# A change to a kernel

A Trainium2 kernel in raw Bass. Each change is traced through the code before it is run; then its result is given, and at the end why.

## The inputs

From the reference program:

~~~python
kernel_name = 'mk_vit_tower_d2_tok_img4096_r4_d197e6'
~~~

The reference program's inputs, by name, type and shape:

~~~text
x: float32 [32, 64, 64, 2]
L0_tok_A_abslog: float32 [64, 64]
L0_tok_A_phase: float32 [64, 64]
L0_attn_Wq: float32 [1024, 1024]
L0_attn_Wk: float32 [1024, 1024]
L0_attn_Wv: float32 [1024, 1024]
L0_attn_Wo: float32 [1024, 1024]
L0_ffn_w_idx: int32 [1024, 1024]
L0_ffn_absmax: float32 [16384]
L0_ffn_bias: float32 [1024]
L1_attn_W_in: float32 [4096, 1024]
L1_attn_conv_w: float32 [2048, 4]
L1_attn_conv_b: float32 [2048]
L1_attn_Wx: float32 [96, 2048]
L1_attn_dt_ln_w: float32 [64]
L1_attn_b_ln_w: float32 [16]
L1_attn_c_ln_w: float32 [16]
L1_attn_Wdt: float32 [2048, 64]
L1_attn_dt_bias: float32 [2048]
L1_attn_A: float32 [2048, 16]
L1_attn_D_param: float32 [2048]
L1_attn_W_out: float32 [1024, 2048]
L1_ffn_W_base: float32 [1024, 1024]
L1_ffn_b_base: float32 [1024]
L1_ffn_W_router: float32 [8, 1024]
L1_ffn_A: float32 [8, 16, 1024]
L1_ffn_B: float32 [8, 1024, 16]
~~~

## The kernel

This version passes the check below. Parts that the changes do not touch are left out, as marked.

~~~python
from contextlib import ExitStack
import numpy as np
import concourse.bass as bass
from concourse import mybir
F32 = mybir.dt.float32
F32R = mybir.dt.float32r
BF16 = mybir.dt.bfloat16
I32 = mybir.dt.int32
ALU = mybir.AluOpType
ACT = mybir.ActivationFunctionType
AXX = mybir.AxisListType.X
P = 128
NSEQ, S, E = 32, 64, 1024
NMODE = 64
KC = E // P
NB = 8
NBLK = NSEQ // NB
T = NB * S
DI = 2048
DC = DI // P
NST, RDT, TAPS = 16, 64, 4
# ... lines 22 to 29 left out
QKV0, WO0, FFN0, WIN0, GATE0, WOUT0, LA0, LB0, BASE0, NSTRIP = 0, 24, 32, 40, 56, 72, 88, 89, 90, 98
RAW = 2
SPL = 4
AHEAD = 3
# ... lines 34 to 42 left out
CCOL = {}
def constants():
    cols, at = [], 0
# ... lines 46 to 125 left out
class Own:
    def __init__(self, eng, sem, start=0):
        self.eng, self.sem, self.start, self.n = eng, sem, start, 0
    def link(self, ins):
        self.n += 1
        ins.then_inc(self.sem, 1)
        self.eng.wait_ge(self.sem, self.start + self.n)
def tower(nc, ins, out, nblk=NBLK, stop=9):
    with ExitStack() as ctx:
        def sem(name):
            return ctx.enter_context(nc.semaphore(name))
        def sb(name, shape, dt=F32, c=ctx):
            return c.enter_context(nc.sbuf_tensor("sb_" + name, shape, dt))
# ... lines 139 to 147 left out
        bias = sb("bias", [P, KC, 2])
        lnw = sb("lnw", [P, 1])
        def C(name, a=0, n=None):
            c0, w = CCOL[name]
            return cst[:, c0 + a:c0 + (w if n is None else a + n)]
        with ExitStack() as c:
# ... lines 154 to 173 left out
            with ExitStack() as c2:
                low = sb("low", [P, 2, FG, 4, 32], F32, c2)
                low_im = sb("low_im", [P, FG, 4, 32], F32, c2)
                high_ = sb("high", [P, 2, 2, FG, NBLK, KC, NB], F32, c2)
        xs = sb("xs", [P, T])
        hs = xs
        with ExitStack() as c:
            cb_lo = sb("cb_lo", [P, 2, NB, 4, S], F32, c)
# ... lines 182 to 186 left out
        with ExitStack() as c:
            ah = sb("ah", [P, KC, T], F32R, c)
            al = sb("al", [P, KC, T], F32R, c)
            xc = sb("xc", [P, KC, T], F32, c)
            xh = sb("xh", [P, KC, T], F32R, c)
            xl = sb("xl", [P, KC, T], F32R, c)
            rstd = sb("rstd", [P, T], F32, c)
            rcos = sb("rcos", [P, NB, S], F32, c)
            rsin = sb("rsin", [P, NB, S], F32, c)
            with ExitStack() as c2:
                qc = sb("qc", [P, T], F32, c2)
                qs = sb("qs", [P, T], F32, c2)
                kc = sb("kc", [P, T], F32, c2)
                ks = sb("ks", [P, T], F32, c2)
                vf = sb("vf", [P, T], F32, c2)
                vT = sb("vT", [P, T], F32, c2)
                sm = sb("sm", [P, NB, S], F32, c2)
                pT = sb("pT", [P, T], F32, c2)
                ao = sb("ao", [P, NB, S], F32, c2)
                smx = sb("smx", [P, 2, NB], F32, c2)
            with ExitStack() as c2:
# ... lines 208 to 214 stand in the diff
            w16 = sb("w16", [P, T // P, P], F32, c)
            hwh = sb("hwh", [P, T], F32R, c)
            hwl = sb("hwl", [P, T], F32R, c)
        with ExitStack() as c:
            sb("over_lb", [P, 4, T], F32, c)
            cv = sb("cv", [P, 2, NB, S], F32, c)
# ... lines 221 to 223 left out
        with ExitStack() as c:
            cb_hi = sb("cb_hi", [P, 2, NB, 4, S], F32, c)
            dgB = sb("dgB", [P, XT, NQ, 2, 4, 32], F32, c)
            dA = sb("dA", [P, RING, NB, 4, S], F32, c)
            wst = sb("wst", [P, RING, NB, 4, S], F32, c)
# ... lines 229 to 240 left out
        psg = ctx.enter_context(nc.psum_tensor("psg", [P, 4, 512], F32))
        psx = ctx.enter_context(nc.psum_tensor("psx", [P, 4, 512], F32))
# ... lines 243 to 264 left out
        s_upd = sem("s_upd")
        s_mean, s_xc, s_sq, s_squ = sem("s_mean"), sem("s_xc"), sem("s_sq"), sem("s_squ")
        s_r0, s_xh, s_xl = sem("s_r0"), sem("s_xh"), sem("s_xl")
# ... lines 268 to 285 left out
        s_own = {n: sem(f"s_own_{n}") for n in ("norm", "soft", "conv", "scale", "prm", "sp", "y", "route")}
# ... lines 287 to 295 left out
        s_hs = sem("s_hs")
        s_rout, s_w16, s_wTm, s_wT, s_hw, s_hwh, s_hwl = (sem(n) for n in (
            "s_rout", "s_w16", "s_wTm", "s_wT", "s_hw", "s_hwh", "s_hwl"))
# ... lines 299 to 310 stand in the diff
        def block_in(b, k):
            return u[:, k, :] if b else hT[:, 0, k, :, :].rearrange("p b s -> p (b s)")
        def slot(b, i):
# ... lines 314 to 329 left out
        def _(sp):
# ... lines 331 to 358 left out
            def strips(b, i0, n4, src, s0):
                with loop(sp, n4) as jj:
                    for q in range(4):
                        i = i0 + q
                        sp.wait_ge(s_wl, b * NSTRIP + jj * 4 + (i - RAW) + 1 + CR_WL)
# ... lines 364 to 370 left out
            for b in range(nblk):
# ... lines 372 to 382 left out
                if stop >= 4:
                    strips(b, WIN0, 4, ins["w"], WIN0 - KC)
                    sp.wait_ge(s_upd, b * UPDS + 16 + CR_UPD)
# ... lines 386 to 428 left out
                done = {1: 0, 2: 8, 3: 16, 4: 24, 5: 32}[min(stop, 5)]
                if stop >= 5 and b == nblk - 1:
                    for m in range(0, KC, 2):
                        sp.wait_ge(s_upd, b * UPDS + 24 + m + 2 + CR_UPD)
                        sp.dma_start(out[b, :, m:m + 2, :], h[:, m:m + 2, :]).then_inc(s_out, 16)
                else:
                    if stop >= 2:
                        sp.wait_ge(s_upd, b * UPDS + done + CR_UPD)
# ... lines 437 to 441 left out
        def _(pool):
            pool.sem_inc(s_out, 16)
            def split(b, i0, jj=0):
                i = b * NSTRIP + jj * 4 + i0
                pool.wait_ge(s_wh, i + 1)
                pool.tensor_tensor(rest(b, i0), raw[:, i0 % RAW, :, :],
                                   high(b, i0).bitcast(F32), ALU.subtract).then_inc(s_wl, 1)
# ... lines 449 to 486 left out
        def _(act):
# ... lines 488 to 490 left out
            def converted(i):
# ... lines 492 to 495 left out
                A(dqf[:, q, :, :], dqi[:, q, :, :], ACT.Copy).then_inc(s_dqf, 1)
# ... lines 497 to 499 left out
            def masks(i):
# ... lines 501 to 506 left out
                for j in range(BY_ACT[i]):
# ... lines 508 to 510 left out
                    A(away[:, at % 2, :, :], dqf[:, q, :, :], ACT.Abs, bias=C("minus", BY_DVE[i] + j, 1)).then_inc(s_away, 1)
# ... lines 512 to 514 left out
                    A(mka[:, at % RING_ACT, :, :], away[:, at % 2, :, :], ACT.Relu, bias=C("one"), scale=-1.0).then_inc(s_mka, 1)
            def copies(g):
                for n in range(4 * g, 4 * g + 4):
                    act.wait_ge(s_filt, n + 1)
                    A(hT[:, :, :, :, 2 * n:2 * n + 2].rearrange("p b k c e -> p (b k c) e"),
                      psg[:, n % 4, :].rearrange("p (e x) -> p x e", e=2), ACT.Copy).then_inc(s_hT, 1)
# ... lines 521 to 523 left out
            A(tab[:, 0, :, :], tab[:, 0, :, :], ACT.Sin, bias=0.0).then_inc(s_tabA, 1)
            masks(2)
            act.wait_ge(s_tab, TAB_SIN[1])
            A(tab[:, 1, :, :], tab[:, 1, :, :], ACT.Sin, bias=0.0).then_inc(s_tabA, 1)
            masks(3)
            act.wait_ge(s_tab, TAB_SIN[2])
            A(tabs[:, :, :, :], tabs[:, :, :, :], ACT.Sin, bias=0.0).then_inc(s_tabA, 1)
# ... lines 531 to 533 left out
            A(etab[:, :, :], etab[:, :, :], ACT.Exp).then_inc(s_tabA, 1)
            A(etabs[:, :, :], etabs[:, :, :], ACT.Exp).then_inc(s_tabA, 1)
            A(gco[:, 2, :], mode[:, 0, :], ACT.Exp).then_inc(s_tabA, 1)
# ... lines 537 to 543 left out
            def split(b, i0, jj=0):
                act.wait_ge(s_raw[i0 % RAW], 16 * (b * (NSTRIP // RAW) + strip_use(i0, jj, RAW) + 1))
                if b or i0 >= SPL:
                    act.wait_ge(s_strip, strip_done(b, jj * 4 + (i0 - SPL)))
# ... lines 548 to 557 stand in the diff
                act.wait_ge(s_var, 4 * b + L + 1)
                own = Own(act, s_act, b * U_ACT + min(L, 3) + L // 3)
                own.link(A(tA[:, :], psx[:, 1, :], ACT.Ln, bias=C("eps_ln")))
                A(tB[:, :], tA[:, :], ACT.Exp, scale=-0.5).then_inc(s_r0, 1)
            def mean_copy(b):
                act.wait_ge(s_fm, b + 1)
                A(tA[:, :], psx[:, 0, :], ACT.Copy).then_inc(s_fmc, 1)
            U_ACT = 4 + 1
            act.wait_ge(s_cst, 16 * 6)
            for b in range(nblk):
                act.preload_act_table_set(LN_EXP)
                if stop >= 2:
                    if b == 0:
                        mean_copy(0)
                    for i in range(AHEAD if b else 2):
                        split(b, i)
                    norm(b, 0)
                    if b == 0:
                        split(b, 2)
                    for j in range(KC + 1):
                        if j >= 1:
                            act.wait_ge(s_ein, b * KC + j)
                            A(sm[:, :, :], sm[:, :, :], ACT.Exp, scale=0.125).then_inc(s_exp, 1)
                        if j < KC:
                            split(b, 3 * j + 3)
                        if j >= 1:
# ... lines 584 to 586 left out
                            A(pT[:, :], psg[:, 3, :], ACT.Copy).then_inc(s_ptc, 1)
                        if j < KC:
                            split(b, 3 * j + 4)
                        if j >= 1:
# ... lines 591 to 593 left out
                            A(ah[:, j - 1, :], ao[:, :, :].rearrange("p b s -> p (b s)"), ACT.Copy).then_inc(s_ah, 1)
                        if j < KC:
                            split(b, 3 * j + 5)
# ... lines 597 to 599 left out
                            A(vf[:, :], psg[:, 2, :], ACT.Copy).then_inc(s_v, 1)
                    with loop(act, 2) as jj:
                        for q in range(4):
                            if stop >= 3:
                                split(b, WO0 + AHEAD + q, jj)
                            elif q < 1:
                                pass
                    if stop == 2:
                        for i in range(WO0 + AHEAD, FFN0):
                            split(b, i)
                if stop >= 3:
                    norm(b, 1)
                    if stop >= 4:
                        with loop(act, 2) as jj:
                            for q in range(4):
                                split(b, FFN0 + AHEAD + q, jj)
                    else:
                        for i in range(FFN0 + AHEAD, WIN0):
                            split(b, i)
                if stop >= 4:
# ... lines 620 to 629 stand in the diff
                              bias=conv[:, bass.ds(m, 1), TAPS:TAPS + 1].rearrange("p o t -> p (o t)")).then_inc(s_u, 1)
                    def soft(m):
                        x = psg[:, 2, :]
                        dt_bias = conv[:, m, TAPS + 1:TAPS + 2]
# ... lines 634 to 636 left out
                        A(spt[:, 0, :], x, ACT.Abs, bias=dt_bias).then_inc(s_sp, 1)
                        A(dlt[:, m % 2, :], x, ACT.Relu, bias=dt_bias).then_inc(s_sp, 1)
                        act.wait_ge(s_sp, at + 2)
                        A(x, spt[:, 0, :], ACT.Exp, scale=-1.0).then_inc(s_sp, 1)
                        act.wait_ge(s_sp, at + 3)
                        A(spt[:, 1, :], x, ACT.Identity, bias=C("one")).then_inc(s_sp1, 1)
                        act.wait_ge(s_sp1, b * DC + m + 1)
                        A(spt[:, 0, :], spt[:, 1, :], ACT.Ln).then_inc(s_sp2, 1)
                    def settled(m):
                        act.wait_ge(s_dlt, b * DC + m + 1 + CR_DLT)
                        A(dlt[:, m % 2, :], psg[:, 2, :], ACT.Copy).then_inc(s_dlc, 1)
                    def transposed(m):
# ... lines 649 to 651 left out
                        A(duT[:, m % 2, :], psg[:, 3, :], ACT.Copy).then_inc(s_duT, 1)
                    def diagonal(m):
                        if b * DC + m >= 2:
                            act.wait_ge(s_fin, b * DC + m - 1)
                        A(dgD[:, m % 2, :], C("fold"), ACT.Copy, scale=conv[:, m, TAPS + 2:TAPS + 3]).then_inc(s_dgD, 1)
                    def summed(m):
                        act.wait_ge(s_fin, b * DC + m + 1)
                        A(u[:, m, :], psg[:, 2, :], ACT.Copy).then_inc(s_yc, 1)
# ... lines 660 to 666 left out
                    def decay(m, k):
# ... lines 668 to 670 left out
                        for n in range(4):
                            ins_ = A(dA[:, (m * NQ + k) % RING, :, n, 1:S], dlt[:, m % 2, :].rearrange("p (b s) -> p b s", b=NB)[:, :, 1:S],
                                     ACT.Exp, scale=a_sb[:, m * NST + 4 * k + n:m * NST + 4 * k + n + 1])
                        ins_.then_inc(s_dA, 1)
                    def prm_square():
                        act.wait_ge(s_prm, 2 * b + 1)
                        A(sq[0:PRM, 0, :], psx[0:PRM, 0, :], ACT.Square).then_inc(s_prms, 1)
                    def prm_root():
                        act.wait_ge(s_prm, 2 * b + 2)
                        own = Own(act, s_act, b * U_ACT + 3)
                        own.link(A(sq[0:PRM, 1, :], psx[0:PRM, 1, :], ACT.Ln, bias=C("eps_rms")[0:PRM, :]))
                        A(sq[0:PRM, 1, :], sq[0:PRM, 1, :], ACT.Exp, scale=-0.5).then_inc(s_prmA, 1)
                    def c_store():
                        act.wait_ge(s_xs, b + 1)
                        for k in range(NQ):
                            act.dma_start(c_rows[b, k, 0].rearrange("(b n s) -> n b s", b=NB, n=4),
                                          xs[RDT + NST + 4 * k:RDT + NST + 4 * k + 4, :].rearrange("p (b s) -> p b s", b=NB)
                                          ).then_inc(s_crow, 16)
                    def c_spread(k):
                        act.wait_ge(s_crow, 16 * NQ * (b + 1))
                        act.wait_ge(s_hst, 16 * b + 16)
                        act.dma_start((cb_lo, cb_hi)[k // 2][:, k % 2, :, :, :].rearrange("p b n s -> p (b n s)"),
                                      c_rows[b, k].to_broadcast([P, NB * 4 * S])).then_inc(s_cb, 16)
                    def gate(m, x):
                        act.wait_ge(s_gr, b * DC + m + 1)
                        act.wait_ge(s_gst[m % 2], b * 16 * (DC // 2) + m // 2 * 16 + 16)
                        A(gt[:, m % 2, :], x, ACT.Silu).then_inc(s_gt, 1)
                        act.wait_ge(s_gt, b * DC + m + 1 + CR_GT)
# ... lines 699 to 706 stand in the diff
                        if m == 2:
                            act.preload_act_table_set(LN_EXP)
                            prm_root()
                        if m == 4:
# ... lines 711 to 756 left out
                    def y_high(ms):
                        for m in ms:
                            act.wait_ge((s_y, s_yo)[m % 2], b * (DC // 2) + m // 2 + 1)
                            A(yh[:, m, :], u[:, m, :], ACT.Copy).then_inc(s_yh, 1)
# ... lines 761 to 764 left out
                    split(b, WOUT0 + AHEAD)
# ... lines 766 to 768 left out
                    for i in range(WOUT0 + AHEAD + 1, BASE0 + 2 if stop >= 5 else LA0):
                        split(b, i)
                if stop >= 5:
                    norm(b, 3)
# ... lines 773 to 779 stand in the diff
                    act.wait_ge(s_hw, b + 1)
                    A(hwh[:, :], wT[:, :], ACT.Copy).then_inc(s_hwh, 1)
                    if b + 1 < nblk:
                        mean_copy(b + 1)
                    for i in range(BASE0 + 5, NSTRIP):
                        split(b, i)
        @block.tensor
        def _(pe):
            mm = pe.matmul
            pe.wait_ge(s_mode, 80)
            pe.wait_ge(s_diag, 16)
            def dequant(i):
# ... lines 792 to 794 left out
                def codes(n, mask, first, last):
                    for part in range(PART0[n], PART0[n + 1]):
                        for r in range(2):
                            ins_ = mm(psx[64 * r:64 * r + 64, q, :], dg[:, part, :].bitcast(BF16), mask[:, r, :],
# ... lines 799 to 828 left out
            def strip(b, i0, jj, bank, X, Xl, start=True, stop_=True, k0=0, between=None):
                pe.wait_ge(s_wl, b * NSTRIP + jj * 4 + i0 + 1 + CR_WL)
                s_ = slot(b, i0)
                n = 0
                for w_, x_ in ((wh, X), (wl, X), (wh, Xl)):
                    for k in range(KC):
# ... lines 835 to 839 left out
                        if n == 2 * KC and isinstance(jj, int) and i0 + 4 * jj == NSTRIP - 1:
                            ins_.then_inc(s_xfree, 1)
                return ins_.then_inc(s_strip, 1)
            def normed(b, L):
                return (lambda k: pe.wait_ge(s_xh, b * LNU + L * KC + k + 1),
                        lambda k: pe.wait_ge(s_xl, b * LNU + L * KC + k + 1))
# ... lines 846 to 849 left out
            def stat(b, L, k):
                if k % 4 == 3:
                    pe.wait_ge(s_sq, b * LNU + L * KC + k + 1)
                    over_tiles(1, lambda n: C("over32"), lambda n: sq[:, n, :], k - 3).then_inc(s_squ, 1)
            def variance(b, L):
                pe.wait_ge(s_sqc, 4 * b + L + 1)
                mm(psx[:, 1, :], C("mean"), tA[:, :], start=True, stop=True).then_inc(s_var, 1)
            def pair_of(b, i0, banks, X, Xl, ready):
                def highs(k):
                    ready[0](k)
                    for s in range(2):
                        for n, w_ in enumerate((wh, wl)):
                            mm(psg[:, banks[s], :], w_[:, slot(b, i0 + s), k, :], X[:, k, :], start=(k == 0 and n == 0), stop=False)
                def lows(s, ks):
                    for k in ks:
                        ready[1](k)
                        ins_ = mm(psg[:, banks[s], :], wh[:, slot(b, i0 + s), k, :], Xl[:, k, :], start=False, stop=(k == KC - 1))
# ... lines 867 to 880 left out
            def first_mean(b):
# ... lines 882 to 885 left out
                for k in (0, 4):
                    ins_ = over_tiles(0, lambda n: C("over32"), lambda n: block_in(b, n), k)
                ins_.then_inc(s_fm, 1)
            def mean_fold(b):
# ... lines 890 to 899 stand in the diff
                for m in range(2, KC):
                    upd(b, 8 * p + m - 3)
                    strip(b, i0 + m % 4, m // 4, m % 4, X, Xl)
# ... lines 903 to 906 left out
            for b in range(nblk):
                if stop >= 2:
# ... lines 909 to 911 left out
                    def turned(j):
                        pe.wait_ge(s_prob, b * KC + j)
                        for t in range(4):
                            ins_ = pe.transpose(psg[:, 3, t * P:(t + 1) * P],
                                                sm[:, 2 * t:2 * t + 2, :].rearrange("p b s -> p (b s)"), C("ident"))
                        ins_.then_inc(s_ptm, 1)
# ... lines 918 to 931 stand in the diff
                        if j >= 1:
                            pe.wait_ge(s_ao, b * KC + j)
# ... lines 934 to 941 stand in the diff
                    def values(j):
                        pe.wait_ge(s_vT, b * KC + j + 1)
                        for t in range(T // P):
                            ins_ = pe.transpose(psg[:, 2, t * P:(t + 1) * P], vT[:, t * P:(t + 1) * P], C("ident"))
# ... lines 946 to 948 left out
                    strip_pair(b, 0, (0, 1), xh, xl, normed(b, 0), 0)
                    strip(b, 2, 0, 2, xh, xl)
                    pe.wait_ge(s_qk, b * 16 + 1)
                    strip(b, 3, 0, 0, xh, xl)
                    logits(0)
                    values(0)
                    for j in range(1, KC):
                        if j >= 2:
                            pe.wait_ge(s_qk, b * 16 + 2 * j - 1)
                            strip(b, 3 * j, 0, 0, xh, xl)
# ... lines 959 to 961 left out
                        strip(b, 3 * j + 1, 0, 1, xh, xl)
# ... lines 963 to 967 left out
                        strip(b, 3 * j + 2, 0, 2, xh, xl, between=None if j >= 2 else lambda: weighted(1))
# ... lines 969 to 987 left out
                if stop >= 4:
# ... lines 989 to 1011 left out
                    def logarithm(m):
                        pe.wait_ge(s_own["sp"], b * 2 * DC + 2 * m + 2)
# ... lines 1014 to 1025 left out
                    def drives(m, g):
# ... lines 1027 to 1030 left out
                        for e in range(2):
                            i = 2 * j + e
                            for c in range(2):
                                for r in range(2):
                                    r0 = 64 * r
# ... lines 1036 to 1039 left out
                    def sums(m, k, half):
# ... lines 1041 to 1050 left out
                        for c in range(2):
                            for r in range(2):
                                r0 = 64 * r
# ... lines 1054 to 1057 left out
                        if last:
                            pe.wait_ge(s_dgD, b * DC + m + 1)
                            for c in range(2):
                                for r in range(2):
                                    r0 = 64 * r
# ... lines 1063 to 1098 left out
                    def prm_means():
                        pe.wait_ge(s_prms, b + 1)
                        mm(psx[0:PRM, 1, :], C("rms", 0, PRM)[0:PRM, :], sq[0:PRM, 0, :], start=True, stop=True).then_inc(s_prm, 1)
# ... lines 1102 to 1162 left out
                if stop >= 5:
# ... lines 1164 to 1167 left out
                    for k in range(KC):
                        pe.wait_ge(s_xh, b * LNU + 3 * KC + k + 1)
# ... lines 1170 to 1177 left out
                    for k in range(KC):
                        pe.wait_ge(s_xl, b * LNU + 3 * KC + k + 1)
# ... lines 1180 to 1219 left out
        def _(v):
            tt, ts, stt = v.tensor_tensor, v.tensor_scalar, v.scalar_tensor_tensor
# ... lines 1222 to 1226 left out
            v.sem_inc(s_upd, CR_UPD)
# ... lines 1228 to 1234 left out
            def masks(i):
# ... lines 1236 to 1239 left out
                for j in range(BY_DVE[i]):
# ... lines 1241 to 1243 left out
                    ts(mkd[:, at % RING_DVE, :, :], dqf[:, q, :, :], C("code", j, 1), None, ALU.is_equal).then_inc(s_mkd, 1)
            def weights(i):
# ... lines 1246 to 1250 left out
                tt(dqw[:, q, :], psx[:, q, :], dqa[:, q, :], ALU.mult).then_inc(s_dq, 1)
# ... lines 1252 to 1329 left out
            for e in range(2):
# ... lines 1331 to 1333 left out
                own.link(tt(coef[:, e, :, :], coef[:, e, :, :], x, ALU.add))
            masks(7)
            def powers(g):
# ... lines 1337 to 1339 left out
                def low_of(e):
                    return (tabs[:, e, a:z, 0:4].unsqueeze(3).to_broadcast([P, FG, 4, 32]),
                            tab[:, e, a:z, :].unsqueeze(2).to_broadcast([P, FG, 4, 32]))
                for e in range(2):
                    for blk in range(NBLK):
                        tt(high_[:, g % 2, e, :, blk, :, :],
                           coef[:, e, a:z, blk * NB:(blk + 1) * NB].unsqueeze(2).to_broadcast([P, FG, KC, NB]),
                           tabs[:, e, a:z, 4:12].unsqueeze(3).to_broadcast([P, FG, KC, NB]), ALU.mult)
# ... lines 1348 to 1351 left out
                tt(low[:, g % 2, :, :, :], low[:, g % 2, :, :, :], low_im[:, :, :, :], ALU.add).then_inc(s_px, 1)
# ... lines 1353 to 1358 left out
                for i in LATE[g]:
                    masks(i)
            for i in range(HALVES - 2, HALVES):
# ... lines 1362 to 1373 stand in the diff
                    tt(xl[:, k, :], xc[:, k, :], xh[:, k, :].bitcast(F32), ALU.subtract).then_inc(s_xl, 1)
                if L == 0 and b >= 1:
# ... lines 1376 to 1394 stand in the diff
            def scaled(b, at, x):
                Own(v, s_own["scale"], b * SCALES + at).link(tt(x, x, rstd[:, :], ALU.mult))
            def hk(m):
                return h[:, m, :] if isinstance(m, int) else h[:, bass.ds(m, 1), :].rearrange("p o t -> p (o t)")
            def start_sum(b, L):
                settle(v)
                v.memset(hs[:, :], 0.0).then_inc(s_hs, 1)
            def add_to_sum(b, L, m):
# ... lines 1403 to 1408 stand in the diff
                for m in range(KC):
                    if True:
                        q = m % 4
                        if which == 1:
                            v.wait_ge(s_base, b * KC + m + 1)
                        else:
                            v.wait_ge(s_strip, strip_done(b, m + i0))
# ... lines 1416 to 1424 stand in the diff
                            add_to_sum(b, L, m)
                        if which == 1 and b + 1 < nblk:
                            if m == 0:
                                v.wait_ge(s_mean, 4 * b + 5)
                            centre(b + 1, 0, m)
            def over_b(name, lo=0, hi=P):
                return C(name)[lo:hi, :].unsqueeze(1).to_broadcast([hi - lo, NB, S])
            for b in range(nblk):
                if stop >= 2:
                    norm(b, 0)
                    for j in range(KC + 1):
                        if j >= 1:
                            own = Own(v, s_own["soft"], b * 4 * KC + 4 * (j - 1))
# ... lines 1438 to 1447 stand in the diff
                               ALU.subtract).then_inc(s_ein, 1)
                            v.wait_ge(s_exp, b * KC + j)
                            own.link(v.tensor_reduce(smx[:, 1, :], sm[:, :, :], AXX, ALU.add))
                            own.link(v.reciprocal(smx[:, 1, :], smx[:, 1, :]))
                            tt(sm[:, :, :], sm[:, :, :], smx[:, 1, :].unsqueeze(2).to_broadcast([P, NB, S]),
                               ALU.mult).then_inc(s_prob, 1)
                        if j < KC:
                            for t, (xcos, xsin) in enumerate(((qc, qs), (kc, ks))):
                                v.wait_ge(s_strip, strip_done(b, 3 * j + t))
                                if j >= 1:
                                    v.wait_ge(s_perm, b * 16 + 2 * j - 1 + t)
                                src = psg[:, t, :].rearrange("p (b s) -> p b s", b=NB)
# ... lines 1460 to 1465 stand in the diff
                                    v.wait_ge(s_rot, b * 16 + 2 * j - 1 + t)
                                v.stream_shuffle(psx[:, t, :], xsin[:, :], [n ^ 1 for n in range(32)]).then_inc(s_perm, 1)
                        if j >= 1:
# ... lines 1469 to 1471 left out
                            for par in range(2):
                                ins_ = v.tensor_copy(ao[:, :, :].rearrange("p (a t) s -> p t a s", t=2)[:, par, :, :],
                                                     psx[:, 2 + par, :].rearrange("p (a t s) -> p t a s", t=2, s=S)[:, par, :, :])
                            ins_.then_inc(s_ao, 1)
                        if j < KC:
                            for t, xcos in enumerate((qc, kc)):
                                v.wait_ge(s_qk, b * 16 + 2 * j + 1 + t)
                                v.wait_ge(s_perm, b * 16 + 2 * j + 1 + t)
                                tt(xcos[:, :], xcos[:, :], psx[:, t, :], ALU.add).then_inc(s_rot, 1)
                        if j >= 1:
# ... lines 1482 to 1485 left out
                            tt(al[:, j - 1, :], ao[:, :, :].rearrange("p b s -> p (b s)"), ah[:, j - 1, :].bitcast(F32),
                               ALU.subtract).then_inc(s_al, 1)
                        if j < KC:
# ... lines 1489 to 1491 left out
                            tt(vT[:, :], psg[:, 2, :], rstd[:, :], ALU.mult).then_inc(s_vT, 1)
                    add_loop(b, WO0, None, 1)
                if stop >= 3:
                    v.wait_ge(s_upd, b * UPDS + 8 + CR_UPD)
                    norm(b, 1)
                    add_loop(b, FFN0, 0, 2)
                if stop >= 4:
                    v.wait_ge(s_upd, b * UPDS + 16 + CR_UPD)
                    norm(b, 2)
                    with loop(v, DC // 4) as jj:
                        for q in range(4):
# ... lines 1503 to 1508 left out
                            v.wait_ge(s_strip, strip_done(b, m + WIN0))
# ... lines 1510 to 1512 left out
                            for d in (1, 2, 3):
                                ins_ = stt(y[:, :, d:S], x[:, :, 0:S - d], tap(3 - d), y[:, :, d:S], ALU.mult, ALU.add)
# ... lines 1515 to 1517 left out
                    def soft_sum(m):
                        x = psg[:, 2, :]
                        own = Own(v, s_own["sp"], b * 2 * DC + m * 2)
                        v.wait_ge(s_sp1, b * DC + m + 1)
                        own.link(stt(x, spt[:, 1, :], 1.0, x, ALU.subtract, ALU.subtract))
                        tt(x, dlt[:, m % 2, :], x, ALU.subtract).then_inc(s_own["sp"], 1)
# ... lines 1524 to 1533 left out
                    def scan(m, g):
# ... lines 1535 to 1540 left out
                        x = (m * NQ + k) % RING
                        v.tensor_tensor_scan(wst[:, x, 4 * j:4 * j + 4, :, :].rearrange("p b n s -> p (b n s)"),
                                             dA[:, x, 4 * j:4 * j + 4, :, :].rearrange("p b n s -> p (b n s)"),
                                             psx[:, 2 * j:2 * j + 2, :].rearrange("p a t -> p (a t)"), 0.0,
# ... lines 1545 to 1551 stand in the diff
                        v.wait_ge(s_bt, b + 1)
                        for i in range(XT):
                            for e in range(2):
                                ins_ = tt(dgB[:, i, :, e, :, :],
                                          psg[:, 3, i * PRM + RDT:i * PRM + RDT + NST].rearrange("p (k n) -> p k n", n=4)
                                          .unsqueeze(3).to_broadcast([P, NQ, 4, 32]),
                                          C("token", 32 * e, 32).unsqueeze(1).unsqueeze(1).to_broadcast([P, NQ, 4, 32]), ALU.mult)
                        ins_.then_inc(s_dgB, 1)
                    for m in range(DC):
                        v.wait_ge(s_strip, strip_done(b, m + GATE0))
                        if m < DC - 1:
                            tt(psg[:, m % 2, :], psg[:, m % 2, :], rstd[:, :], ALU.mult).then_inc(s_gr, 1)
                        else:
                            v.memset(dA[:, 2:RING, :, :, :].rearrange("p k b n s -> p (k b n) s")[:, :, 0:1], 0.0).then_inc(s_z, 1)
                            v.wait_ge(s_gst[1], b * 16 * (DC // 2) + m // 2 * 16 + 16)
                            tt(gt[:, 1, :], psg[:, m % 2, :], rstd[:, :], ALU.mult).then_inc(s_gr, 1)
# ... lines 1568 to 1594 left out
                    def y_low(ks):
                        for k in ks:
                            v.wait_ge(s_yh, b * DC + YH_AT[k] + 1)
                            tt(yl[:, k, :], u[:, k, :], yh[:, k, :].bitcast(F32), ALU.subtract).then_inc(s_yl, 1)
# ... lines 1599 to 1604 left out
                    gated(DC - 1)
                    v.wait_ge(s_acc, (b + 1) * DC * NQ)
                    y_low(YL_ORDER[8:16])
                    start_sum(b, 3)
# ... lines 1609 to 1617 stand in the diff
                    own = Own(v, s_own["route"], b * 19)
                    def by_e(a):
# ... lines 1620 to 1625 stand in the diff
                    v.wait_ge(s_rout, b + 1)
                    tt(tB[:, :], psx[:, 2, :], rstd[:, :], ALU.mult).then_inc(s_lg, 1)
                    v.wait_ge(s_rT, b + 1)
                    own.link(v.tensor_copy(lg, psx[:, 3, 0:T // P * NEXP]))
                    for x, top, one in ((lg, m1, o1), (l2, m2, o2)):
                        own.link(v.tensor_reduce(top, by_e(x), AXX, ALU.max))
                        own.link(tt(by_e(one), by_e(x), spread(top), ALU.is_equal))
                        own.link(tt(one, one, C("tie"), ALU.mult))
                        own.link(v.tensor_reduce(pick, by_e(one), AXX, ALU.max))
                        own.link(tt(by_e(one), by_e(C("tie")), spread(pick), ALU.is_equal))
                        if x is lg:
                            own.link(stt(l2, o1, -3e38, lg, ALU.mult, ALU.add))
                    tt(ex, m2, m1, ALU.subtract).then_inc(s_rex, 1)
                    v.wait_ge(s_rex, 2 * b + 2)
                    own.link(ts(r1, ex, 1.0, None, ALU.add))
                    own.link(v.reciprocal(r1, r1))
                    own.link(ts(r1, r1, LORA_SCALE, None, ALU.mult))
                    own.link(tt(r2, r1, ex, ALU.mult))
                    own.link(tt(by_e(o1), by_e(o1), spread(r1), ALU.mult))
                    own.link(tt(by_e(o2), by_e(o2), spread(r2), ALU.mult))
                    own.link(tt(o1, o1, o2, ALU.add))
                    assert own.n == 19, own.n
                    v.tensor_copy(w16[:, :, :].rearrange("p t (e r) -> p t e r", r=RANK),
                                  by_e(o1).unsqueeze(3).to_broadcast([P, T // P, NEXP, RANK])).then_inc(s_w16, 1)
                    v.wait_ge(s_wT, b + 1)
                    v.wait_ge(s_strip, strip_done(b, LA0))
                    tt(wT[:, :], wT[:, :], psg[:, 3, :], ALU.mult).then_inc(s_hw, 1)
                    v.wait_ge(s_hw, b + 1)
                    v.wait_ge(s_hwh, b + 1)
                    tt(hwl[:, :], wT[:, :], hwh[:, :].bitcast(F32), ALU.subtract).then_inc(s_hwl, 1)
# ... lines 1656 to 1702 left out
~~~

## The check

Each version is built for the chip and then run in the instruction-level simulator with its race detector on. The run must end, and the outputs must be finite and agree with the reference within bounds. A version can fail by a data race, a semaphore race, a deadlock, NaN or inf, wrong values, a read of memory that it has not written, or a refusal by the build. The simulator fills memory that was never written with NaN and refuses most reads of bytes that still belong to an earlier tile.

## Change 1, to the kernel above

~~~diff
--- before.py
+++ after.py
@@ -208,7 +208,6 @@
                 sq = sb("sq", [P, KC, T], F32, c2)
                 tA = sb("tA", [P, T], F32, c2)
                 tB = tA
-                rt = sb("rt", [P, 8, 32], F32, c2)
         with ExitStack() as c:
             lb = [sb(f"lb{n}", [P, KC, P], F32R, c) for n in range(2)]
             wT = sb("wT", [P, T], F32, c)
@@ -299,12 +298,13 @@
         s_rex = sem("s_rex")
         s_base = sem("s_base")
         s_xfree = sem("s_xfree")
+        s_updA, s_meanA, s_xcA = sem("s_updA"), sem("s_meanA"), sem("s_xcA")
         s_sqc, s_var, s_fm, s_fmc, s_lg = sem("s_sqc"), sem("s_var"), sem("s_fm"), sem("s_fmc"), sem("s_lg")
         CR_STRIP, CR_WL, CR_UPD, CR_CONV, CR_U, CR_GT = 1, 2, 4, 4, 2, 4
         CR_DM, CR_DLT, CR_SCAN, CR_Y = 2, 1, 2, 2
         block = ctx.enter_context(nc.Block())
         LNU = 4 * KC
-        SCALES = 2 + 2 * KC
+        SCALES = 2 + 2 * KC + 1
         UPDS = 4 * KC
         def strip_done(b, i):
             return b * NSTRIP + i + 1 + CR_STRIP
@@ -548,10 +548,16 @@
                 A(high(b, i0), raw[:, i0 % RAW, :, :], ACT.Copy).then_inc(s_wh, 1)
             def norm(b, L):
                 for k in range(KC):
-                    act.wait_ge(s_xc, b * LNU + L * KC + k + 1)
-                    if L == 0 and b >= 1:
-                        act.wait_ge(s_xfree, b)
-                    A(xh[:, k, :], xc[:, k, :], ACT.Copy).then_inc(s_xh, 1)
+                    if L and k == 0:
+                        act.wait_ge(s_xcA, 3 * b + L)
+                        A(xh[:, 0, 0:T // 2], xc[:, 0, 0:T // 2], ACT.Copy)
+                        act.wait_ge(s_xc, b * LNU + L * KC + 1)
+                        A(xh[:, 0, T // 2:T], xc[:, 0, T // 2:T], ACT.Copy).then_inc(s_xh, 1)
+                    else:
+                        act.wait_ge(s_xc, b * LNU + L * KC + k + 1)
+                        if L == 0 and b >= 1:
+                            act.wait_ge(s_xfree, b)
+                        A(xh[:, k, :], xc[:, k, :], ACT.Copy).then_inc(s_xh, 1)
                     A(sq[:, k, :], xc[:, k, :], ACT.Square).then_inc(s_sq, 1)
                 act.wait_ge(s_squ, 8 * b + 2 * L + 2)
                 A(tA[:, :], psx[:, 1, :], ACT.Copy).then_inc(s_sqc, 1)
@@ -620,10 +626,11 @@
                     norm(b, 2)
                     if b == 0:
                         act.wait_ge(s_h0, 16)
+                    split(b, WIN0 + AHEAD)
                     with loop(act, DC // 4) as jj:
                         for q in range(4):
                             m = jj * 4 + q
-                            split(b, WIN0 + AHEAD + q, jj)
+                            split(b, WIN0 + AHEAD + 1 + q, jj)
                             act.wait_ge(s_conv, b * DC + m + 1 + CR_CONV)
                             A(u[:, bass.ds(m, 1), :].rearrange("p o t -> p (o t)"),
                               cv[:, q % 2, :, :].rearrange("p b s -> p (b s)"), ACT.Silu,
@@ -699,8 +706,8 @@
                         settle(act)
                         act.dma_start(gates[b, m], gt[:, m % 2, :]).then_inc(s_gst[m % 2], 16)
                     for m in range(DC):
-                        split(b, GATE0 + AHEAD + m)
                         if m < DC - 1:
+                            split(b, GATE0 + AHEAD + 1 + m)
                             gate(m, psg[:, m % 2, :])
                         if m == 1:
                             prm_square()
@@ -773,7 +780,8 @@
                     split(b, BASE0 + 2)
                     split(b, BASE0 + 3)
                     act.wait_ge(s_rex, 2 * b + 1)
-                    A(rt[:, 5, 0:4], rt[:, 5, 0:4], ACT.Exp).then_inc(s_rex, 1)
+                    ex = psx[:, 2, T // 2 + 5 * 32:T // 2 + 5 * 32 + 4]
+                    A(ex, ex, ACT.Exp).then_inc(s_rex, 1)
                     split(b, BASE0 + 4)
                     act.wait_ge(s_wTm, b + 1)
                     A(wT[:, :], psx[:, 1, :], ACT.Copy).then_inc(s_wT, 1)
@@ -890,10 +898,14 @@
                 pe.wait_ge(s_fmc, b + 1)
                 mm(psx[:, 0, :], C("mean"), tA[:, :], start=True, stop=True).then_inc(s_mean, 1)
             def norm(b, L):
+                halves = [(psx[:, 2 * c, 0:T // 2], slice(c * T // 2, (c + 1) * T // 2)) for c in range(2)]
                 pe.wait_ge(s_hs, (3 * b + L) * KC)
-                mm(psx[:, 0, :], C("mean"), hs[:, :], start=True, stop=False)
+                for mean, cols in halves:
+                    mm(mean, C("mean"), hs[:, cols], start=True, stop=False)
+                pe.wait_ge(s_updA, 3 * b + L)
+                mm(halves[0][0], C("mean"), h[:, KC - 1, halves[0][1]], start=False, stop=True).then_inc(s_meanA, 1)
                 pe.wait_ge(s_upd, b * UPDS + L * 8 + CR_UPD)
-                mm(psx[:, 0, :], C("mean"), h[:, KC - 1, :], start=False, stop=True).then_inc(s_mean, 1)
+                mm(halves[1][0], C("mean"), h[:, KC - 1, halves[1][1]], start=False, stop=True).then_inc(s_mean, 1)
             def upd(b, n):
                 pe.wait_ge(s_upd, b * UPDS + n + CR_UPD)
             def out_rest(b, i0, p, X, Xl):
@@ -918,14 +930,13 @@
                     def weighted(j):
                         pe.wait_ge(s_ptc, b * KC + j)
                         settle(pe)
-                        for par in range(2):
-                            for bb in range(par, NB, 2):
-                                for e in range(2):
-                                    r0 = 64 * par
-                                    ins_ = mm(psx[64 * e:64 * e + 64, 2 + par, bb * S:(bb + 1) * S],
-                                              vf[r0:r0 + 64, (bb // 2) * P + 64 * e:(bb // 2) * P + 64 * e + 64],
-                                              pT[r0:r0 + 64, (bb // 2) * P + 64 * e:(bb // 2) * P + 64 * e + 64],
-                                              start=True, stop=True)
+                        for bb in range(NB):
+                            for e in range(2):
+                                r0, c0 = 64 * (bb % 2), 64 * (e ^ bb % 2)
+                                ins_ = mm(psx[64 * e:64 * e + 64, 2 + bb % 2, bb * S:(bb + 1) * S],
+                                          vf[r0:r0 + 64, (bb // 2) * P + 64 * e:(bb // 2) * P + 64 * e + 64],
+                                          pT[r0:r0 + 64, (bb // 2) * P + c0:(bb // 2) * P + c0 + 64],
+                                          start=True, stop=True)
                         ins_.then_inc(s_pv, 1)
                     def logits(j):
                         pe.wait_ge(s_rot, b * 16 + 2 * j + 2)
@@ -934,8 +945,8 @@
                         settle(pe)
                         for bb in range(NB):
                             for e in range(2):
-                                r0 = 64 * e
-                                ins_ = mm(psx[r0:r0 + 64, 2 + e, bb * S:(bb + 1) * S],
+                                r0, c0 = 64 * e, 64 * (e ^ bb % 2)
+                                ins_ = mm(psx[c0:c0 + 64, 2 + e, bb * S:(bb + 1) * S],
                                           qc[r0:r0 + 64, bb * S:(bb + 1) * S], kc[r0:r0 + 64, bb * S:(bb + 1) * S],
                                           start=True, stop=True)
                         ins_.then_inc(s_logit, 1)
@@ -1362,12 +1373,20 @@
                 weights(i)
             def newton(own, var, eps, r0, r):
                 own.link(stt(var, var, eps, r0, ALU.add, ALU.mult))
-                own.link(tt(var, var, r0, ALU.mult))
-                own.link(ts(var, var, -0.5, 1.5, ALU.mult, ALU.add))
-                own.link(tt(r, var, r0, ALU.mult))
+                own.link(stt(var, var, -0.5, r0, ALU.mult, ALU.mult))
+                own.link(stt(r, var, 1.5, r0, ALU.add, ALU.mult))
             def centre(b, L, k):
-                x = h[:, k, :] if L else block_in(b, k)
-                tt(xc[:, k, :], x, psx[:, 0, :], ALU.subtract).then_inc(s_xc, 1)
+                if L:
+                    mean = psx[:, :, :].rearrange("p (c a) t -> p c a t", c=2)[:, :, 0, 0:T // 2]
+                    tt(xc[:, k, :].rearrange("p (c t) -> p c t", c=2), h[:, k, :].rearrange("p (c t) -> p c t", c=2),
+                       mean, ALU.subtract).then_inc(s_xc, 1)
+                else:
+                    tt(xc[:, k, :], block_in(b, k), psx[:, 0, :], ALU.subtract).then_inc(s_xc, 1)
+            def centre_halves(b, L):
+                v.wait_ge(s_meanA, 3 * b + L)
+                tt(xc[:, 0, 0:T // 2], h[:, 0, 0:T // 2], psx[:, 0, 0:T // 2], ALU.subtract).then_inc(s_xcA, 1)
+                v.wait_ge(s_mean, 4 * b + L + 1)
+                tt(xc[:, 0, T // 2:T], h[:, 0, T // 2:T], psx[:, 2, 0:T // 2], ALU.subtract).then_inc(s_xc, 1)
             def norm(b, L):
                 def low(k):
                     v.wait_ge(s_xh, b * LNU + L * KC + k + 1)
@@ -1376,19 +1395,24 @@
                     for k in range(KC):
                         low(k)
                 else:
-                    v.wait_ge(s_mean, 4 * b + L + 1)
-                    if L == 0:
+                    if L:
+                        centre_halves(b, L)
+                    else:
+                        v.wait_ge(s_mean, 4 * b + 1)
                         v.wait_ge(s_cst, 16 * 6)
+                        centre(b, 0, 0)
                     for k in range(KC):
-                        centre(b, L, k)
+                        if k >= 1:
+                            centre(b, L, k)
                         if k >= 2:
                             low(k - 2)
                     low(KC - 2)
                     low(KC - 1)
                 v.wait_ge(s_r0, 4 * b + L + 1)
-                newton(Own(v, s_own["norm"], b * 16 + L * 4), psx[:, 1, :], C("eps_ln"), tB[:, :], rstd[:, :])
+                newton(Own(v, s_own["norm"], b * 13 + 3 * L + min(L, 1)), psx[:, 1, :], C("eps_ln"), tB[:, :],
+                       rstd[:, :] if L else psx[:, 1, :])
                 if L == 0:
-                    r = rstd[:, :].rearrange("p (b s) -> p b s", b=NB)
+                    r = psx[:, 1, :].rearrange("p (b s) -> p b s", b=NB)
                     own = Own(v, s_own["scale"], b * SCALES)
                     own.link(tt(rcos[:, :, :], over_b("cos"), r, ALU.mult))
                     own.link(tt(rsin[:, :, :], over_b("sin"), r, ALU.mult))
@@ -1403,6 +1427,7 @@
                 v.wait_ge(s_upd, b * UPDS + (L - 1) * 8 + m + 1 + CR_UPD)
                 v.wait_ge(s_hs, (3 * b + L - 1) * KC + m + 1)
                 tt(hs[:, :], hs[:, :], hk(m), ALU.add).then_inc(s_hs, 1)
+            HALVES_OF_T = ((slice(0, T // 2), s_updA), (slice(T // 2, T), s_upd))
             def add_loop(b, i0, which, L=None):
                 if L is not None:
                     start_sum(b, L)
@@ -1416,9 +1441,18 @@
                         if which is None:
                             if m == 0 and b >= 1:
                                 v.wait_ge(s_out, 16 * b + 16)
-                            tt(h[:, m, :], block_in(b, m), psg[:, q, :], ALU.add).then_inc(s_upd, 1)
+                            if m < KC - 1:
+                                tt(h[:, m, :], block_in(b, m), psg[:, q, :], ALU.add).then_inc(s_upd, 1)
+                            else:
+                                for cols, done in HALVES_OF_T:
+                                    tt(h[:, m, cols], block_in(b, m)[:, cols], psg[:, q, cols], ALU.add).then_inc(done, 1)
+                        elif which == 0 and m == KC - 1:
+                            own = Own(v, s_own["scale"], b * SCALES + m + 2)
+                            for cols, done in HALVES_OF_T:
+                                own.link(tt(psg[:, q, cols], psg[:, q, cols], rstd[:, cols], ALU.mult))
+                                stt(h[:, m, cols], psg[:, q, cols], bias[:, m, 0:1], h[:, m, cols], ALU.add, ALU.add).then_inc(done, 1)
                         else:
-                            scaled(b, m + 2 + which * KC, psg[:, q, :])
+                            scaled(b, m + 2 + which * (KC + 1), psg[:, q, :])
                             stt(hk(m), psg[:, q, :], bias[:, m, which:which + 1],
                                 hk(m), ALU.add, ALU.add).then_inc(s_upd, 1)
                         if L is not None and m < KC - 1:
@@ -1438,10 +1472,12 @@
                             v.wait_ge(s_logit, b * KC + j)
                             if j >= 2:
                                 v.wait_ge(s_ptm, b * KC + j - 1)
-                            for e in range(2):
-                                r = slice(64 * e, 64 * e + 64)
-                                ins_ = tt(sm[r, :, :], psx[r, 2 + e, :].rearrange("p (b s) -> p b s", b=NB),
-                                          over_b("causal", 64 * e, 64 * e + 64), ALU.add)
+                            for c in range(2):
+                                for par in range(2):
+                                    r = slice(64 * c, 64 * c + 64)
+                                    ins_ = tt(sm[r, :, :].rearrange("p (a t) s -> p t a s", t=2)[:, par, :, :],
+                                              psx[r, 2 + (c ^ par), :].rearrange("p (a t s) -> p t a s", t=2, s=S)[:, par, :, :],
+                                              C("causal")[r, :].unsqueeze(1).to_broadcast([64, NB // 2, S]), ALU.add)
                             own.link(ins_)
                             own.link(v.tensor_reduce(smx[:, 0, :], sm[:, :, :], AXX, ALU.max))
                             tt(sm[:, :, :], sm[:, :, :], smx[:, 0, :].unsqueeze(2).to_broadcast([P, NB, S]),
@@ -1460,6 +1496,8 @@
                                 tt(xcos[:, :].rearrange("p (b s) -> p b s", b=NB), src, rcos[:, :, :], ALU.mult)
                                 tt(xsin[:, :].rearrange("p (b s) -> p b s", b=NB), src, rsin[:, :, :], ALU.mult
                                    ).then_inc(s_qk, 1)
+                            if j == 0:
+                                Own(v, s_own["norm"], b * 13 + 3).link(v.tensor_copy(rstd[:, :], psx[:, 1, :]))
                             for t, xsin in enumerate((qs, ks)):
                                 v.wait_ge(s_qk, b * 16 + 2 * j + 1 + t)
                                 if j >= 1:
@@ -1545,7 +1583,7 @@
                                              ALU.mult, ALU.add).then_inc(s_scan, 1)
                     def prm_norm():
                         v.wait_ge(s_prmA, b + 1)
-                        own = Own(v, s_own["prm"], b * 4)
+                        own = Own(v, s_own["prm"], b * 3)
                         newton(own, psx[0:PRM, 1, :], C("eps_rms")[0:PRM, :], sq[0:PRM, 1, :], sq[0:PRM, 1, :])
                         stt(xs[0:PRM, :], psx[0:PRM, 0, :], lnw[0:PRM, :], sq[0:PRM, 1, :], ALU.mult, ALU.mult).then_inc(s_xs, 1)
                     def diagonals():
@@ -1609,9 +1647,12 @@
                     v.wait_ge(s_hld, 16 * b + 16)
                     for m in range(KC):
                         v.wait_ge(s_strip, strip_done(b, m * 2 + 1 + WOUT0))
-                        tt(hk(m), hk(m), psg[:, m % 2 if m else 3, :], ALU.add).then_inc(s_upd, 1)
                         if m < KC - 1:
+                            tt(hk(m), hk(m), psg[:, m % 2 if m else 3, :], ALU.add).then_inc(s_upd, 1)
                             add_to_sum(b, 3, m)
+                        else:
+                            for cols, done in HALVES_OF_T:
+                                tt(h[:, m, cols], h[:, m, cols], psg[:, m % 2, cols], ALU.add).then_inc(done, 1)
                 if stop >= 5:
                     v.wait_ge(s_upd, b * UPDS + 24 + CR_UPD)
                     norm(b, 3)
@@ -1620,6 +1661,7 @@
                         return a.rearrange("p (t e) -> p t e", e=NEXP)
                     def spread(a):
                         return a.unsqueeze(2).to_broadcast([P, T // P, NEXP])
+                    rt = psx[:, 2, T // 2:T].rearrange("p (n e) -> p n e", n=8)
                     lg, o1, o2, l2 = (rt[:, n, :] for n in range(4))
                     m1, m2, ex, pick = rt[:, 4, 0:4], rt[:, 4, 4:8], rt[:, 5, 0:4], rt[:, 5, 4:8]
                     r1, r2 = rt[:, 6, 0:4], rt[:, 6, 4:8]
~~~

### Trace

1. The hunks, in order.
 - `rt` leaves SBUF.
 - New semaphores `s_updA`, `s_meanA`, `s_xcA`; `SCALES` becomes 19.
 - ACT `norm` copies `xh[:, 0]` in two halves for L ≥ 1.
 - ACT splits one strip earlier through WIN and GATE.
 - The ACT router `Exp` runs on `psx` bank 2, columns 416 to 419.
 - PE `norm` puts the mean halves into `psx` banks 0 and 2, columns 0 to 255.
 - `logits` permutes partitions by `bb % 2`; `weighted` and the masked add index to match.
 - `newton` takes three steps; at L = 0 its result stays in `psx` bank 1 and is copied to `rstd` later.
 - `centre` and `centre_halves` read the split mean.
 - The last update of `h` in `add_loop` and after WOUT is made in halves.
 - The `prm` base becomes `b * 3`.
 - `rt` becomes `psx[:, 2, T // 2:T]`, viewed as 8 × 32.

2. Own counts for `norm`, with base `b * 13 + 3 * L + min(L, 1)`. L = 0 starts at 0 and ends at 3. The `rstd` copy starts at 3 and ends at 4. L = 1 runs 4 to 7, L = 2 runs 7 to 10, L = 3 runs 10 to 13. The next block starts at 13, so the chain is exact. `prm` has three links and base `b * 3`, which also matches.

3. Own counts for `scale`. `rcos` and `rsin` take 1 and 2. For `which == 0`, m = 0 to 6 start at 2 to 8, and m = 7 starts at 9 with two links, ending at 11. For `which == 1`, `m + 2 + 9` starts at 11 and ends at 19 = `SCALES`. No gap.

4. The new semaphores. `s_updA` rises once in the WO, FFN and WOUT updates, so `3 * b + L` for L = 1, 2, 3 is met by the matching one. `s_meanA` and `s_xcA` follow at the same rate. Could PE wait for `s_updA` while DVE waits for PE? DVE raises it after `strip_done` of the last strip, which PE issued before `norm`. There is no cycle.

5. The newton algebra. The lines give (var + eps)·r0, then times −0.5·r0, then (that + 1.5)·r0, the same formula as before. `var` is the only PSUM tensor input; `tB` or `sq` is SBUF. At L = 0, `r` is `psx[:, 1, :]`, read with `over_b("cos")` from SBUF. The copy into `rstd` stands before the `stream_shuffle` that overwrites bank 1 at t = 1, and before `vT` reads `rstd`; both follow the link's wait.

6. The attention permutation. Head e of token block bb writes partitions 64·(e ^ bb%2) of bank 2 + e. For bb = 0, e = 1 that is rows 64 to 127, bank 3; for bb = 1, e = 1 it is rows 0 to 63, bank 3. The add reads `psx[r, 2 + (c ^ par)]`: c = 0, par = 1 takes bank 3, which is e = 1. `turned` moves partition 64·c to column offset 64·c, and `weighted` takes `c0 = 64 * (e ^ bb % 2)`. The index agrees for bb = 7 too. Each bank sees one row tile only: `logits` ties bank 2 + e to r0 = 64·e, and `weighted` ties bank 2 + bb%2 to r0 = 64·(bb%2). The two-row-tile collision does not arise.

7. The splits. Before: 43 to 58 in the conv loop, 59 to 74 in the gate loop. After: 43, then 44 to 59, then 60 to 74. Same set, same order. `split` 59 waits for strip 55, which PE can run because strip 55 was split at m = 11. In the gate loop, split 60 + m waits for strip 56 + m, on which `s_gr` depends anyway. SP's loads for 59 stand in left-out lines.

8. The split mean. PE starts a group in bank 0 and one in bank 2, so neither `start` clears the other's bits. DVE reads bank 0 after `s_meanA` while PE finishes bank 2, a different bank. Bank 2's earlier readers, the `ao` copies, precede the `s_hs` increments PE waits for. `centre` uses one PSUM input, `mean`, beside `h`.

9. Bank 2 in `norm(b, 3)`. DVE reads `psx[:, 2, 0:256]` for k = 0 to 7, while PE enters `for k in range(KC)` with `pe.wait_ge(s_xh, b * LNU + 3 * KC + k + 1)`. At k = 0 only the first tile is copied and seven centres remain. Does the router product, later read as `psx[:, 2, :]` after `s_rout`, begin there? The matmul lines are left out, so this remains a possible race, not an established one.

10. The router scratch. `tt(tB[:, :], psx[:, 2, :], rstd[:, :], ALU.mult)` reads bank 2, and `lg` is written after `s_rT`. Every slot is written before it is read: `lg`, `m1`, `o1`, `pick`, `l2`, `m2`, `o2`, `ex`, `r1`, `r2`. The ACT `Exp` is a one-input PSUM op, ordered by `s_rex`.

11. Are the DVE operands legal now? `lg, o1, o2, l2` and `m1, m2, ex, pick` are all views of `rt`, now PSUM. `tt(by_e(one), by_e(x), spread(top), ALU.is_equal)` takes `lg` and `m1`: two PSUM tensor inputs. So do `stt(l2, o1, -3e38, lg, ...)`, `tt(ex, m2, m1, ...)`, `tt(r2, r1, ex, ...)`, `tt(by_e(o1), by_e(o1), spread(r1), ...)` and `tt(o1, o1, o2, ...)`. The Trainium skill's PSUM page allows a VectorE instruction at most one tensor input from PSUM, and says a second one is read as zeros without an error on the chip. The exemption for pointer scalars does not apply: `spread` is a broadcast tensor operand.

12. What would follow if such an instruction ran? With the second input zero, `lg == 0` replaces `lg == max`, so `o1` is mostly zero, and `tt(o1, o1, o2)` drops `o2`. The LoRA weights would be wrong and finite. By the operand rule, the instruction is illegal before any value matters.

13. Ranking. Counts, attention indices and splits close. Step 11's operands break a stated hardware rule on every schedule; step 9 is only possible. The forecast is a refusal over the router's two-PSUM-input instructions, with wrong values the next likelihood if they are let through. The Trainium skill does not say whether the builder tests this, which leaves room for a pass.

Verdict before the run: the build refuses it (chance of passing: 36 in 100).

### Result

The version was refused by the build.

~~~text
AssertionError: tensor_tensor: in0 and in1 cannot both be in PSUM; an instruction reads at most one non-scalar input from PSUM (copy one to SBUF first)
  line 1741, in kernel: tower(nc, aps, out)
  line 1230, in tower: @block.vector
  line 1674, in _: own.link(tt(by_e(one), by_e(x), spread(top), ALU.is_equal))
~~~

## Trying a fix

Step 11 found this fault: line 1674's `in0` is `lg` and its `in1` is `spread(m1)`, both views of the moved `rt`. A repair needs SBUF scratch for the whole chain; `tB`, free after `s_rT`, supplies it without restoring the allocation.

~~~diff
--- before.py
+++ after.py
@@ -781,5 +781,5 @@
                     split(b, BASE0 + 3)
                     act.wait_ge(s_rex, 2 * b + 1)
-                    ex = psx[:, 2, T // 2 + 5 * 32:T // 2 + 5 * 32 + 4]
+                    ex = tB[:, 5 * 32:5 * 32 + 4]
                     A(ex, ex, ACT.Exp).then_inc(s_rex, 1)
                     split(b, BASE0 + 4)
@@ -1662,5 +1662,5 @@
                     def spread(a):
                         return a.unsqueeze(2).to_broadcast([P, T // P, NEXP])
-                    rt = psx[:, 2, T // 2:T].rearrange("p (n e) -> p n e", n=8)
+                    rt = tB[:, 0:T // 2].rearrange("p (n e) -> p n e", n=8)
                     lg, o1, o2, l2 = (rt[:, n, :] for n in range(4))
                     m1, m2, ex, pick = rt[:, 4, 0:4], rt[:, 4, 4:8], rt[:, 5, 0:4], rt[:, 5, 4:8]
~~~

All router operands return to SBUF, so the refusal should go, and no space or count changes. The new risk is reuse of `tB`: its logits are likely consumed by the transposes before `s_rT`, and `mean_copy(b + 1)` overwrites `tA` only after `s_hw`, behind the last scratch read. Step 9's possible race over bank 2 may still appear, because the router matmuls are left out. Chance of passing: 64 in 100.

The patched version passed the check.

The run confirms that the scratch views in `tB` clear the refusal and that no race or wrong value follows; the patched version was not run on a chip. The patch cures the fault. It gives up the scratch's place in PSUM and keeps `rt` out of the SBUF allocations. That `tB` is "free after `s_rT`" was a guess at left-out readers of `tB`, such as the transposes, and the passing check bears it out. A repair does not need SBUF scratch for the whole chain, as the try says: one tensor input of each instruction in SBUF is enough. Nor do all router operands lie in SBUF: `psx[:, 2, :]` and `psx[:, 3, 0:T // P * NEXP]` are still read from PSUM, each as the only PSUM input of its instruction.

## Why change 1 failed

The deciding rule is the Trainium skill's, on its PSUM page: a VectorE instruction may take at most one tensor input from PSUM. A broadcast view made by `spread` is still a tensor input, so the pointer-scalar exemption does not reach it. Before the change, `rt` lay in SBUF, so instructions that combined two of its views had no PSUM input from it.

On a chip. The build refuses this version, so no program exists and nothing reaches a chip.

The trace in hindsight. The forecast was right, and step 11 decided it. Step 13's open question, whether the builder tests the rule, is settled: it does.

Step 1 says too much of `add_loop`: the last update of `h` is made in halves for `which` None and 0, but stays whole for `which == 1`. Step 8 is incomplete where it says "Bank 2's earlier readers, the `ao` copies". The scans also read `psx[:, 2 * j:2 * j + 2, :]`, which takes in bank 2 at j = 1. The counts in steps 2, 3 and 7 hold on recounting: 13 `norm` and 3 `prm` links per block, `SCALES` = 19, splits 43 to 74.

Step 9's possible race rests on left-out matmul lines. The patched version leaves the split mean and the router product in bank 2 as they were, and its check reported no race. Step 12's values were never reached. Step 7's SP loads rest on left-out lines.

To carry over. When scratch tiles move from SBUF to PSUM, list both tensor inputs of every VectorE instruction on them, broadcast views included, and confirm that at most one is in PSUM. Checking only that each slot is written before it is read does not show this.
